# A change to a kernel

A Trainium2 kernel in raw Bass. Each change is traced through the code before it is run; then its result is given, and at the end why.

## The inputs

The reference program's inputs, by name, type and shape:

~~~text
x: float32 [16, 128, 128]
ctx_1024: float32 [16, 128, 128]
L0_xattn_w_q: float32 [128, 128]
L0_xattn_b_q: float32 [128]
L0_xattn_w_k: float32 [128, 128]
L0_xattn_b_k: float32 [128]
L0_xattn_w_v: float32 [128, 128]
L0_xattn_b_v: float32 [128]
L0_xattn_w_out: float32 [128, 128]
L0_xattn_b_out: float32 [128]
L0_ffn_router_w: float32 [16, 128]
L0_ffn_router_b: float32 [16]
L0_ffn_expert_w: float32 [16, 128, 128]
L1_xattn_gamma_x: float32 [128]
L1_xattn_beta_x: float32 [128]
L1_xattn_gamma_l: float32 [128]
L1_xattn_beta_l: float32 [128]
L1_xattn_Wq: float32 [128, 512]
L1_xattn_Wkv: float32 [128, 1024]
L1_xattn_Wo: float32 [512, 128]
L1_ffn_Wqkv: float32 [6, 128, 3072]
L1_ffn_q_scale: float32 [6, 64]
L1_ffn_k_scale: float32 [6, 64]
L1_ffn_Wo: float32 [6, 1024, 128]
L1_ffn_ln_g: float32 [6, 128]
L1_ffn_ln_b: float32 [6, 128]
L1_ffn_W1: float32 [6, 128, 682]
L1_ffn_b1: float32 [6, 682]
L1_ffn_W2: float32 [6, 341, 128]
L1_ffn_b2: float32 [6, 128]
~~~

## The kernel

This version passes the check below. Parts that the changes do not touch are left out, as marked.

~~~python
from contextlib import ExitStack
import concourse.bass as bass
from concourse import mybir
F32 = mybir.dt.float32
BF16 = mybir.dt.bfloat16
ALU = mybir.AluOpType
ACT = mybir.ActivationFunctionType
AX = mybir.AxisListType
B, S, D = 16, 128, 128
HALF = D // 2
UNITS = 4 * B
UNROLL = 8
LN_EPS = 1e-5
CREDIT = 1
A_HEADS, A_DIM = 16, 8
EXPERTS, TOP_K, MOE_EPS = 16, 6, 1e-10
C_HEADS, C_DIM = 8, 64
C_INNER = C_HEADS * C_DIM
LAYERS, L_HEADS, L_DIM, WINDOW = 6, 16, 64, 32
L_INNER = L_HEADS * L_DIM
FF = int(D * 4 * 2 / 3)
CHUNKS = [(c, min(128, FF - c)) for c in range(0, FF, 128)]
QK_SCALE = 8.0
MASKED = -1e30
K_IDENT, K_SHIFT, K_COS, K_SIN, K_COST, K_SINT, K_HEAD = 0, 128, 256, 384, 512, 640, 768
K_ALL = K_HEAD + A_HEADS
def drive(eng, stages, units, unroll, per_batch):
    depth = max(skew for skew, _ in stages)
    assert depth <= unroll and units % unroll == 0 and unroll % per_batch == 0
    def slot(first_unit, first_batch, c):
        for skew, fn in stages:
            k = c - skew
            if isinstance(first_unit, int) and not 0 <= first_unit + k < units:
                continue
            fn(first_unit + k, first_batch + k // per_batch, k % unroll)
    for c in range(unroll):
        slot(0, 0, c)
    with eng.Fori(1, units // unroll) as i:
        for c in range(unroll):
            slot(i * unroll, i * (unroll // per_batch), c)
    for c in range(depth):
        slot(units, units // per_batch, c)
def build(nc, t, out):
    with ExitStack() as ctx:
        def sb(name, shape, dt=F32):
            return ctx.enter_context(nc.sbuf_tensor(name, shape, dt))
        def sem(name):
            return ctx.enter_context(nc.semaphore(name))
        def need(eng, s, before, n):
            if isinstance(n, int):
                n = max(n, 0)
                if isinstance(before, int) and before + n <= 0:
                    return
            eng.wait_ge(s, before + n + CREDIT)
        bank = ctx.enter_context(nc.psum_tensor("bank", [128, 8, 512], F32))
        X = sb("X", [128, B, D])
        Y = sb("Y", [128, B, D])
        CTX = sb("CTX", [128, B, D])
# ... lines 59 to 133 left out
        l_qkT = sb("l_qkT", [128, 2, 512])
        l_v = sb("l_v", [128, UNROLL, 4, L_DIM + 1])
        l_oT = sb("l_oT", [128, 2, 8, 128])
        f_w1 = sb("f_w1", [128, 2 * FF])
# ... lines 138 to 156 left out
        def stage_sems(prefix, names):
            made = {n: sem(prefix + n) for n in names.split()}
            stage_all.extend(made.values())
            return made
        core = "s_done peaked sub_done exp_done turned probT_done pv_done rsum_done o_done "
# ... lines 162 to 165 left out
        c = stage_sems("c_", core + "stats ln_stat pool_ln ln_rstd n1_done stats2 ln_stat2 pool_ln2 ln_rstd2 n_done "
                 "x_turned kvT_done v_proj v_done qk_proj rot_done evac_done rope_done o_turned oT_done out_done "
                 "res_done y_copied y_stats y_stat y_pool y_rstd y_done")
        l = stage_sems("l_", core + "xin_done x_turned xs_done qk_proj v_proj rot_done sq_done ss_done pool_ss rn_done "
                 "add_done qk_done qk_turned qkT_done v_done o_turned oT_done out_done res_done")
        f = stage_sems("f_", "xs stats stat pool_st rstd n_done turned nT_done hidden gelu_done h_done out_mm yb_done "
                 "y_done")
        block = ctx.enter_context(nc.Block())
        def apart(eng):
            eng.sem_inc(passed[eng.engine], 1)
        def one(t3, b):
            return t3[:, bass.ds(b, 1), :].rearrange("p a n -> p (a n)")
# ... lines 178 to 205 left out
                def layer(n):
                    x = t["L1_ffn_" + n]
                    v = x[bass.ds(ly, 1)]
                    return v.rearrange("a b c -> (a b) c") if len(x.shape) == 3 else v.rearrange("a b -> (a b)")
# ... lines 210 to 228 left out
        FW_DMAS = 5 + 2 * len(CHUNKS) + 1
        @block.gpsimd
        def _(pool):
# ... lines 232 to 238 left out
            def rstd(dst, var, chain, n, done):
                apart(pool)
                pool.tensor_scalar(dst, var, LN_EPS, None, ALU.add).then_inc(chain, 1)
                need(pool, chain, 0, n + 1)
                pool.tensor_tensor(dst, dst, minus_half[:, 0:dst.shape[1]], ALU.pow).then_inc(done, 1)
            def a_rstd(u, b, j):
                if j % 4 == 0:
                    need(pool, a["ln_stat"], 0, b + 1)
                    rstd(ln_rs[:, 0:1], ln_mv[:, 0, 1:2], a["pool_ln"], b, a["ln_rstd"])
            def a_mask_k(u, b, j):
                g = j % 4
                need(pool, a["qk_done"], 0, b + 1)
                need(pool, a["s_done"], 0, u - 1)
                pool.tensor_tensor(a_km[:, j % 2], a_k[:, j // 4, None, :].broadcast_to([128, 4, 128]),
                                   head_of[:, 4 * g:4 * g + 4, None].broadcast_to([128, 4, 128]),
                                   ALU.mult).then_inc(a["km_done"], 1)
            pool.wait_ge(ld_const, 16)
            drive(pool, [(3, a_mask_k), (0, a_rstd)], UNITS, UNROLL, 4)
            pool.wait_ge(ld_sc, 32)
            for k, at in enumerate((K_COS, K_SIN)):
# ... lines 259 to 272 left out
            def m_rstd(u, b, j):
                need(pool, m["ln_stat"], 0, b + 1)
                rstd(ln_rs[:, j:j + 1], ln_mv[:, j, 1:2], m["pool_ln"], b, m["ln_rstd"])
            drive(pool, [(0, m_rstd)], B, 2, 1)
            def c_rstd(u, b, j):
                if j % 4 == 0:
                    need(pool, c["ln_stat"], 0, b + 1)
                    rstd(ln_rs[:, 0:2], ln_mv[:, 0:2, 1], c["pool_ln"], b, c["ln_rstd"])
            def c_rstd2(u, b, j):
                if j % 4 == 0:
                    need(pool, c["ln_stat2"], 0, b + 1)
                    rstd(ln_rs[:, 2:3], ln_mv[:, 2, 1:2], c["pool_ln2"], b, c["ln_rstd2"])
            def y_rstd(u, b, j):
                if j % 4 == 3:
                    need(pool, c["y_stat"], 0, b + 1)
                    rstd(ln_rs[:, 3:4], ln_mv[:, 3, 1:2], c["y_pool"], b, c["y_rstd"])
            drive(pool, [(0, c_rstd), (1, c_rstd2), (7, y_rstd)], UNITS, UNROLL, 4)
            with pool.Fori(0, LAYERS) as ly:
                ub = ly * UNITS
                def l_norm(u, b, j):
                    k = j % 2
                    need(pool, l["rot_done"], ub, u + 1)
                    need(pool, l["qk_turned"], ub, u - 1)
                    pool.tensor_tensor(l_qk[:, k], l_rot[:, k, 0], l_rot[:, k, 1], ALU.add).then_inc(l["add_done"], 1)
# ... lines 297 to 304 left out
                    pool.tensor_tensor(v, v, l_rn[:, k, :, None].broadcast_to([128, 8, L_DIM]),
                                       ALU.mult).then_inc(l["qk_done"], 1)
                drive(pool, [(1, l_norm)], UNITS, UNROLL, 4)
                fb = ly * 4
                pool.wait_ge(ld_fw, (ly + 1) * (16 * FW_DMAS))
# ... lines 310 to 320 left out
        def _(pe):
            def turn(s, base, u, j):
                need(pe, s["exp_done"], base, u + 1)
                need(pe, s["probT_done"], base, u)
                for h in range(4):
                    ins = pe.transpose(bank[:, 5, h * 128:(h + 1) * 128], prob[:, j % 2, h * 128:(h + 1) * 128],
                                       ident)
                ins.then_inc(s["turned"], 1)
# ... lines 329 to 336 left out
            def a_turn_x(u, b, j):
                if j % 4 == 0:
                    k = j // 4
                    need(pe, a["n_done"], 0, b + 1)
                    need(pe, a["xT_done"], 0, b)
                    pe.transpose(bank[:, 2, 0:128], n1[:, k], ident)
                    pe.transpose(bank[:, 2, 128:256], nx[:, k], ident).then_inc(a["x_turned"], 1)
            def a_project(u, b, j):
                if j % 4 == 0:
                    k = j // 4
                    need(pe, a["xT_done"], 0, b + 1)
                    need(pe, a["qk_done"], 0, b)
                    need(pe, a["v_done"], 0, b)
                    pe.matmul(bank[:, 0, 0:128], waT[:, 0], xcT[:, k, 0], start=True, stop=True)
                    pe.matmul(bank[:, 0, 128:256], waT[:, 1], xcT[:, k, 1], start=True, stop=True)
                    pe.matmul(bank[:, 1, 0:128], xcT[:, k, 1], waT[:, 2], start=True, stop=True)\
                      .then_inc(a["proj"], 1)
            def a_scores(u, b, j):
                need(pe, a["km_done"], 0, u + 1)
                need(pe, a["qk_done"], 0, b + 1)
                need(pe, a["sub_done"], 0, u - 1)
                pe.matmul(bank[:, 3 + j % 2, :], a_q[:, j // 4], a_km[:, j % 2].rearrange("p h n -> p (h n)"),
                          start=True, stop=True).then_inc(a["s_done"], 1)
            def a_pv(u, b, j):
                need(pe, a["probT_done"], 0, u + 1)
                need(pe, a["v_done"], 0, b + 1)
                need(pe, a["o_done"], 0, u)
                for h in range(4):
                    w = A_DIM + 1
                    ins = pe.matmul(bank[:, 6, h * w:(h + 1) * w], probT[:, j % 2, h * 128:(h + 1) * 128],
                                    a_v[:, j // 4, j % 4 * 4 + h, :], start=True, stop=True)
                ins.then_inc(a["pv_done"], 1)
            def a_output(u, b, j):
                if j % 4 == 3:
                    k = j // 4
                    need(pe, a["o_done"], 0, u + 1)
                    need(pe, a["res_done"], 0, b)
                    pe.transpose(bank[:, 7, 0:128], a_o[:, k], ident).then_inc(a["o_turned"], 1)
                    need(pe, a["oT_done"], 0, b + 1)
                    pe.matmul(bank[:, 7, 128:256], a_oT[:, k], waT[:, 3], start=True, stop=True)\
                      .then_inc(a["out_done"], 1)
            drive(pe, [(4, a_scores), (6, lambda u, b, j: turn(a, 0, u, j)), (2, a_turn_x), (7, a_output),
                       (6, a_pv), (2, a_project)], UNITS, UNROLL, 4)
            def m_turn(u, b, j):
                need(pe, m["n_done"], 0, b + 1)
                need(pe, m["xT_done"], 0, b)
                pe.transpose(bank[:, 2, 0:128], n1[:, j], ident).then_inc(m["turned"], 1)
            def m_logits(u, b, j):
                need(pe, m["xT_done"], 0, b + 1)
                need(pe, m["shifted"], 0, b)
                pe.matmul(bank[:, 0, 0:EXPERTS], m_xT[:, j], rwT[:], start=True, stop=True).then_inc(m["logits"], 1)
            def m_experts(u, b, j):
                need(pe, m["xT_done"], 0, b + 1)
                need(pe, m["prod_done"], 0, b)
                for q in range(4):
                    ins = pe.matmul(bank[:, 3 + q, :], m_xT[:, j],
                                    ew[:, 4 * q:4 * q + 4, :].rearrange("p e n -> p (e n)"), start=True, stop=True)
                ins.then_inc(m["experts"], 1)
            drive(pe, [(1, m_turn), (1, m_logits), (1, m_experts)], B, 2, 1)
            pe.wait_ge(ld_c, 16 * 10)
            def c_turn_x(u, b, j):
                if j % 4 == 0:
                    k = j // 4
                    need(pe, c["n_done"], 0, b + 1)
                    need(pe, c["kvT_done"], 0, b)
                    pe.transpose(bank[:, 2, 0:128], nx[:, k], ident)
                    pe.transpose(bank[:, 2, 128:256], n2[:, k], ident).then_inc(c["x_turned"], 1)
            def c_values(u, b, j):
                tile = j % 4
                if tile < 2:
                    need(pe, c["kvT_done"], 0, b + 1)
                    need(pe, c["v_done"], 0, b * 2 + tile)
                    pe.matmul(bank[:, 1, :], c_kvT[:, j // 4, tile], c_wkv[:, C_INNER:], start=True, stop=True)\
                      .then_inc(c["v_proj"], 1)
            def c_project(u, b, j):
                k, p = j // 4, j % 4
                w = slice(128 * p, 128 * p + 128)
                need(pe, c["kvT_done"], 0, b + 1)
                need(pe, c["evac_done"], 0, u)
                both = c_kvT[:, k].rearrange("p t n -> p (t n)")
                pe.matmul(bank[:, 0, 0:128], c_wq[:, w], c_kvT[:, k, 1], start=True, stop=True)
                pe.matmul(bank[:, 0, 128:384], c_wkv[:, w], both, start=True, stop=True)
                pe.matmul(bank[:, 0, 384:512], c_wks[:, w], c_kvT[:, k, 0], start=True, stop=True)\
                  .then_inc(c["qk_proj"], 1)
            def c_scores(u, b, j):
                need(pe, c["evac_done"], 0, u + 1)
                need(pe, c["rope_done"], 0, u + 1)
                need(pe, c["sub_done"], 0, u)
                for h in range(2):
                    r = slice(64 * h, 64 * h + 64)
                    ins = pe.matmul(bank[:, 3 + h, 0:256], c_q[r, j % 2], c_k[r, j % 2], start=True, stop=True)
                ins.then_inc(c["s_done"], 1)
            def c_pv(u, b, j):
                need(pe, c["probT_done"], 0, u + 1)
                need(pe, c["v_done"], 0, b * 2 + 2)
                need(pe, c["o_done"], 0, u)
                w = C_DIM + 1
                for h in range(2):
                    for tile in range(2):
                        n = h * 2 + tile
                        ins = pe.matmul(bank[:, 6, h * w:(h + 1) * w], probT[:, j % 2, n * 128:(n + 1) * 128],
                                        c_v[:, j // 4, tile, 2 * (j % 4) + h, :], start=tile == 0, stop=tile == 1)
                ins.then_inc(c["pv_done"], 1)
            def c_output(u, b, j):
                k = j // 4
                need(pe, c["o_done"], 0, u + 1)
                need(pe, c["oT_done"], 0, u)
                need(pe, c["res_done"], 0, b)
                pe.transpose(bank[:, 7, 0:128], o[:, j % 2, 0:128], ident).then_inc(c["o_turned"], 1)
                if j % 4 == 3:
                    need(pe, c["oT_done"], 0, u + 1)
                    for p in range(4):
                        ins = pe.matmul(bank[:, 7, 128:256], c_oT[:, k, p], c_wo[:, p], start=p == 0, stop=p == 3)
                    ins.then_inc(c["out_done"], 1)
            drive(pe, [(3, c_project), (3, c_values), (6, lambda u, b, j: turn(c, 0, u, j)), (4, c_scores),
                       (7, c_output), (6, c_pv), (2, c_turn_x)], UNITS, UNROLL, 4)
            with pe.Fori(0, LAYERS) as ly:
                ub, bb = ly * UNITS, ly * B
                def l_turn_x(u, b, j):
                    if j % 4 == 0:
                        need(pe, l["xin_done"], bb, b + 1)
                        need(pe, l["oT_done"], ub, u - 5)
                        need(pe, l["res_done"], bb, b - 2)
                        need(pe, l["xs_done"], bb * 2, b * 2)
                        pe.transpose(bank[:, 7, 384:512], xin[:, j // 4], ident).then_inc(l["x_turned"], 1)
                def l_project(u, b, j):
                    g = j % 4
                    w = l_w[:].rearrange("p (t n) -> p t n", t=3)
                    need(pe, l["xs_done"], bb * 2, b * 2 + 2)
                    need(pe, l["sq_done"], ub, u)
                    pe.matmul(bank[:, 0, :].rearrange("p (q n) -> p q n", q=2), xsT[:, j // 4],
                              w[:, 0:2, 256 * g:256 * g + 256], start=True, stop=True).then_inc(l["qk_proj"], 1)
                    need(pe, l["v_done"], ub, u)
                    pe.matmul(bank[:, 1, 0:256], xsT[:, j // 4], w[:, 2, 256 * g:256 * g + 256],
                              start=True, stop=True).then_inc(l["v_proj"], 1)
                def l_turn_qk(u, b, j):
                    need(pe, l["qk_done"], ub, u + 1)
                    need(pe, l["qkT_done"], ub, u)
                    for n in range(4):
                        ins = pe.transpose(bank[:, 2, n * 128:(n + 1) * 128],
                                           l_qk[:, j % 2, n * 128:(n + 1) * 128], ident)
                    ins.then_inc(l["qk_turned"], 1)
                def l_scores(u, b, j):
                    need(pe, l["qkT_done"], ub, u + 1)
                    need(pe, l["sub_done"], ub, u)
                    for r in range(2):
                        pe.matmul(bank[:, 3 + r, 0:256], ident_bf, mask_bf, start=True, stop=False,
                                  skip_group_check=True)
                    for p in range(2):
                        for r in range(2):
                            rows = slice(64 * r, 64 * r + 64)
                            ins = pe.matmul(bank[:, 3 + r, 128 * p:128 * p + 128],
                                            l_qkT[rows, j % 2, 128 * p:128 * p + 128],
                                            l_qkT[rows, j % 2, 256 + 128 * p:384 + 128 * p],
                                            start=False, stop=True, skip_group_check=True)
                    ins.then_inc(l["s_done"], 1)
                def l_pv(u, b, j):
                    need(pe, l["probT_done"], ub, u + 1)
                    need(pe, l["v_done"], ub, u + 1)
                    need(pe, l["o_done"], ub, u)
                    w = L_DIM + 1
                    for h in range(4):
                        n = h % 2 * 2 + h // 2
                        ins = pe.matmul(bank[:, 6, h * w:(h + 1) * w], probT[:, j % 2, n * 128:(n + 1) * 128],
                                        l_v[:, j, h, :], start=True, stop=True)
                    ins.then_inc(l["pv_done"], 1)
                def l_turn_o(u, b, j):
                    r = j % 4
                    need(pe, l["o_done"], ub, u + 1)
                    need(pe, l["oT_done"], ub, u)
                    need(pe, l["res_done"], bb, b)
                    turned = b + (r + 5) // 4 + 1
                    if isinstance(turned, int):
                        turned = min(turned, B)
                    need(pe, l["xs_done"], bb * 2, turned * 2)
                    for p in range(2):
                        ins = pe.transpose(bank[:, 7, p * 128:(p + 1) * 128], o[:, j % 2, p * 128:(p + 1) * 128],
                                           ident)
                    ins.then_inc(l["o_turned"], 1)
                def l_output(u, b, j):
                    if j % 4 == 3:
                        need(pe, l["oT_done"], ub, u + 1)
                        turned = b + 3
                        if isinstance(turned, int):
                            turned = min(turned, B)
                        need(pe, l["xs_done"], bb * 2, turned * 2)
                        for p in range(8):
                            ins = pe.matmul(bank[:, 7, 256:384], l_oT[:, j // 4, p], l_wo[:, p],
                                            start=p == 0, stop=p == 7)
                        ins.then_inc(l["out_done"], 1)
                pe.wait_ge(ld_lw, (ly + 1) * 32)
                drive(pe, [(1, l_project), (3, l_turn_qk), (5, lambda u, b, j: turn(l, ub, u, j)), (3, l_scores),
                           (6, l_turn_o), (0, l_turn_x), (5, l_pv), (6, l_output)], UNITS, UNROLL, 4)
                fb = ly * 4
                need(pe, l["res_done"], 0, (ly + 1) * B)
                pe.wait_ge(ld_fw, (ly + 1) * (16 * FW_DMAS))
                def f_shift(g):
                    v = bank[:, 0, :].rearrange("p (a n) -> p a n", a=4)
                    yg = Y[:, 4 * g:4 * g + 4, :]
                    need(pe, f["n_done"], 0, fb + g)
                    pe.matmul(v[:, :, 0:HALF], ident, yg[:, :, 0:HALF], start=True, stop=True)
                    pe.matmul(v[:, :, HALF:], shift_t, yg[:, :, HALF:], start=True, stop=True).then_inc(f["xs"], 1)
                def f_turn(g):
                    need(pe, f["n_done"], 0, fb + g + 1)
                    need(pe, f["nT_done"], 0, fb + g)
                    for n in range(4):
                        ins = pe.transpose(bank[:, 2, n * 128:(n + 1) * 128], f_n[:, n], ident)
                    ins.then_inc(f["turned"], 1)
                def f_hidden(g, k):
                    c0, n = CHUNKS[k]
                    i = len(CHUNKS) * g + k
                    need(pe, f["nT_done"], 0, fb + g + 1)
                    need(pe, f["h_done"], ly * 12, i - 1)
                    at = 3 + i % 2 * 2
                    pe.matmul(bank[0:n, at, :], f_w1[:, FF + c0:FF + c0 + n], f_nT[:, g % 2], start=True, stop=True)
                    pe.matmul(bank[0:n, at + 1, :], f_w1[:, c0:c0 + n], f_nT[:, g % 2], start=True, stop=True)\
                      .then_inc(f["hidden"], 1)
                def f_out(g):
                    need(pe, f["h_done"], 0, ly * 12 + 3 * g + 3)
                    need(pe, f["y_done"], 0, fb + g)
                    for q in range(4):
                        for k, (c0, n) in enumerate(CHUNKS):
                            ins = pe.matmul(bank[:, 7, q * 128:(q + 1) * 128], f_h[0:n, g % 2, k, q * 128:(q + 1) * 128],
                                            f_w2[0:n, k, :], start=k == 0, stop=k == len(CHUNKS) - 1)
                    ins.then_inc(f["out_mm"], 1)
                f_shift(0)
                f_turn(0)
                for g in range(4):
                    f_hidden(g, 0)
                    if g < 3:
                        f_shift(g + 1)
                    f_hidden(g, 1)
                    if g < 3:
                        f_turn(g + 1)
                    f_hidden(g, 2)
                    f_out(g)
        @block.scalar
        def _(act):
            def exp(s, base, u, j, scale):
                need(act, s["sub_done"], base, u + 1)
                need(act, s["turned"], base, u - 1)
                act.activation(prob[:, j % 2, :], sm[:, j % 2, :], ACT.Exp, scale=scale).then_inc(s["exp_done"], 1)
            def copy_prob(s, base, u, j):
                need(act, s["turned"], base, u + 1)
                need(act, s["pv_done"], base, u - 1)
                act.activation(probT[:, j % 2, :], bank[:, 5, :], ACT.Copy).then_inc(s["probT_done"], 1)
            for s in stage_all:
                act.sem_inc(s, CREDIT)
            act.wait_ge(w_turned, 1)
            act.activation(waT[:].rearrange("p a n -> p (a n)"), bank[:, 2, :], ACT.Copy)
            act.activation(rwT[:], bank[:, 1, 0:EXPERTS], ACT.Copy).then_inc(w_copied, 1)
            def a_copy_x(u, b, j):
                if j % 4 == 0:
                    need(act, a["x_turned"], 0, b + 1)
                    need(act, a["proj"], 0, b - 1)
                    act.activation(xcT[:, j // 4].rearrange("p a n -> p (a n)"), bank[:, 2, 0:256], ACT.Copy)\
                       .then_inc(a["xT_done"], 1)
            def a_copy_qk(u, b, j):
                if j % 4 == 0:
                    k = j // 4
                    need(act, a["proj"], 0, b + 1)
                    need(act, a["s_done"], 0, u - 4)
                    need(act, a["km_done"], 0, u - 4)
                    act.activation(a_q[:, k], bank[:, 0, 0:128], ACT.Identity, bias=a_bq[:])
                    act.activation(a_k[:, k], bank[:, 0, 128:256], ACT.Identity, bias=a_bk[:])\
                       .then_inc(a["qk_done"], 1)
            def a_copy_o(u, b, j):
                if j % 4 == 3:
                    need(act, a["o_turned"], 0, b + 1)
                    need(act, a["out_done"], 0, b)
                    act.activation(a_oT[:, j // 4], bank[:, 7, 0:128], ACT.Copy).then_inc(a["oT_done"], 1)
            act.wait_ge(ld_a, 16 * 8)
            drive(act, [(6, lambda u, b, j: copy_prob(a, 0, u, j)), (2, a_copy_x), (7, a_copy_o),
                        (2, a_copy_qk), (4, lambda u, b, j: exp(a, 0, u, j, A_DIM ** -0.5))], UNITS, UNROLL, 4)
            def m_copy_x(u, b, j):
                need(act, m["turned"], 0, b + 1)
                need(act, m["experts"], 0, b - 1)
                act.activation(m_xT[:, j], bank[:, 2, 0:128], ACT.Copy).then_inc(m["xT_done"], 1)
            def m_exp(u, b, j):
                need(act, m["shifted"], 0, b + 1)
                need(act, m["gate_done"], 0, b - 1)
                act.activation(m_e[:, j], m_lg[:, j], ACT.Exp, accum_out=m_es[:, j]).then_inc(m["exp_done"], 1)
            drive(act, [(1, m_copy_x), (1, m_exp)], B, 2, 1)
            act.wait_ge(ld_c, 16 * 10)
            def c_copy_x(u, b, j):
                if j % 4 == 0:
                    k = j // 4
                    need(act, c["x_turned"], 0, b + 1)
                    need(act, c["qk_proj"], 0, u - 4)
                    need(act, c["v_proj"], 0, b * 2 - 2)
                    for tile in range(2):
                        ins = act.activation(c_kvT[:, k, tile], bank[:, 2, tile * 128:(tile + 1) * 128], ACT.Identity,
                                             bias=c_g[:, 2 * tile + 1:2 * tile + 2],
                                             scale=c_g[:, 2 * tile:2 * tile + 1])
                    ins.then_inc(c["kvT_done"], 1)
            def c_copy_v(u, b, j):
                tile = j % 4
                if tile < 2:
                    need(act, c["v_proj"], 0, b * 2 + tile + 1)
                    need(act, c["pv_done"], 0, u - tile - 4)
                    act.activation(c_v[:, j // 4, tile, :, 0:C_DIM],
                                   bank[:, 1, :].rearrange("p (h n) -> p h n", n=C_DIM), ACT.Copy)\
                       .then_inc(c["v_done"], 1)
            def c_copy_qk(u, b, j):
                need(act, c["qk_proj"], 0, u + 1)
                need(act, c["rot_done"], 0, u + 1)
                need(act, c["s_done"], 0, u - 1)
                act.activation(c_q[:, j % 2], bank[:, 0, 0:128], ACT.Copy, scale=C_DIM ** -0.5)
                act.activation(c_k[:, j % 2, 128:256], bank[:, 0, 256:384], ACT.Copy).then_inc(c["evac_done"], 1)
            def c_copy_o(u, b, j):
                need(act, c["o_turned"], 0, u + 1)
                need(act, c["out_done"], 0, b)
                act.activation(c_oT[:, j // 4, j % 4], bank[:, 7, 0:128], ACT.Copy).then_inc(c["oT_done"], 1)
            drive(act, [(3, c_copy_qk), (3, c_copy_v), (6, lambda u, b, j: copy_prob(c, 0, u, j)), (7, c_copy_o),
                        (2, c_copy_x), (4, lambda u, b, j: exp(c, 0, u, j, 1.0))], UNITS, UNROLL, 4)
            with act.Fori(0, LAYERS) as ly:
                ub, bb = ly * UNITS, ly * B
                def l_copy_x(u, b, j):
                    if j % 4 == 0:
                        k = j // 4
                        need(act, l["x_turned"], bb, b + 1)
                        need(act, l["v_proj"], ub, u - 4)
                        act.activation(xsT[0:HALF, k], bank[0:HALF, 7, 384:512], ACT.Copy).then_inc(l["xs_done"], 1)
                        act.activation(xsT[HALF:, k, 1:], bank[HALF:, 7, 384:511], ACT.Copy).then_inc(l["xs_done"], 1)
                def l_copy_v(u, b, j):
                    need(act, l["v_proj"], ub, u + 1)
                    need(act, l["pv_done"], ub, u - 7)
                    act.activation(l_v[:, j, :, 0:L_DIM],
                                   bank[:, 1, 0:256].rearrange("p (h n) -> p h n", n=L_DIM), ACT.Copy)\
                       .then_inc(l["v_done"], 1)
                def l_square(u, b, j):
                    need(act, l["rot_done"], ub, u + 1)
                    need(act, l["ss_done"], ub, u)
                    act.activation(l_sq[:], bank[:, 0, :], ACT.Square).then_inc(l["sq_done"], 1)
                def l_copy_qk(u, b, j):
                    need(act, l["qk_turned"], ub, u + 1)
                    need(act, l["s_done"], ub, u - 1)
                    act.activation(l_qkT[:, j % 2], bank[:, 2, :], ACT.Copy).then_inc(l["qkT_done"], 1)
                def l_copy_o(u, b, j):
                    g = j % 4
                    need(act, l["o_turned"], ub, u + 1)
                    need(act, l["out_done"], bb, b)
                    act.activation(l_oT[:, j // 4, 2 * g:2 * g + 2].rearrange("p a n -> p (a n)"),
                                   bank[:, 7, 0:256], ACT.Copy).then_inc(l["oT_done"], 1)
                drive(act, [(1, l_copy_v), (3, l_copy_qk), (5, lambda u, b, j: copy_prob(l, ub, u, j)),
                            (1, l_square), (6, l_copy_o), (0, l_copy_x),
                            (3, lambda u, b, j: exp(l, ub, u, j, QK_SCALE))], UNITS, UNROLL, 4)
                fb = ly * 4
                act.wait_ge(ld_fw, (ly + 1) * (16 * FW_DMAS))
                def f_copy_n(g):
                    need(act, f["turned"], 0, fb + g + 1)
                    need(act, f["hidden"], ly * 12, 3 * (g - 1))
                    act.activation(f_nT[:, g % 2], bank[:, 2, :], ACT.Identity, bias=f_g[:, 1:2],
                                   scale=f_g[:, 0:1]).then_inc(f["nT_done"], 1)
                def f_gelu(g, k):
                    n = CHUNKS[k][1]
                    i = len(CHUNKS) * g + k
                    need(act, f["hidden"], 0, ly * 12 + i + 1)
                    need(act, f["h_done"], ly * 12, i - 1)
                    act.activation(f_ge[0:n, i % 2], bank[0:n, 3 + i % 2 * 2, :], ACT.Gelu,
                                   bias=f_b1[0:n, 1, k:k + 1]).then_inc(f["gelu_done"], 1)
                f_copy_n(0)
                for g in range(4):
                    f_gelu(g, 0)
                    f_gelu(g, 1)
                    if g < 3:
                        f_copy_n(g + 1)
                    f_gelu(g, 2)
        @block.vector
        def _(dve):
            def normalise(dst, src, k, done):
                dve.tensor_scalar(dst, src, ln_mv[:, k, 0:1], ln_rs[:, k:k + 1], ALU.subtract, ALU.mult)\
                   .then_inc(done, 1)
            def shift_scores(s, base, u, j, scores, blocks):
                k, (_, p, q, w) = j % 2, scores.shape
                need(dve, s["s_done"], base, u + 1)
                dve.tensor_reduce(peak[:, k, 0:blocks], scores, AX.X, ALU.max).then_inc(s["peaked"], 1)
                need(dve, s["exp_done"], base, u - 1)
                need(dve, s["peaked"], base, u + 1)
                peaks = peak[:, k, 0:blocks].rearrange("p (a b) -> p a b", a=p)[:, :, :, None]
                dve.tensor_tensor(sm[:, k].rearrange("p (a b n) -> p a b n", a=p, b=q), scores,
                                  peaks.broadcast_to([128, p, q, w]), ALU.subtract).then_inc(s["sub_done"], 1)
            def divide(s, base, u, j, heads, width, dst):
                ov = bank[:, 6, 0:heads * (width + 1)].rearrange("p (h n) -> p h n", h=heads)
                need(dve, s["pv_done"], base, u + 1)
                dve.reciprocal(rsum[:, j % 2, 0:heads], ov[:, :, width]).then_inc(s["rsum_done"], 1)
                need(dve, s["rsum_done"], base, u + 1)
                dve.tensor_tensor(dst, ov[:, :, 0:width], rsum[:, j % 2, 0:heads, None]
                                  .broadcast_to([128, heads, width]), ALU.mult).then_inc(s["o_done"], 1)
            dve.wait_ge(ld_x, 16)
            dve.wait_ge(ld_ctx, 16)
            dve.wait_ge(ld_a, 16 * 8)
            dve.wait_ge(preset, 1)
            def a_stats(u, b, j):
                if j % 4 == 0:
                    need(dve, a["x_turned"], 0, b - 1)
                    dve.tensor_scalar(nx[:, j // 4], one(CTX, b), 1.0, None, ALU.mult)
                    dve.bn_stats(ln_st[:, 0], one(X, b)).then_inc(a["stats"], 1)
                    need(dve, a["stats"], 0, b + 1)
                    apart(dve)
                    dve.bn_aggr(ln_mv[:, 0], ln_st[:, 0]).then_inc(a["ln_stat"], 1)
            def a_norm(u, b, j):
                if j % 4 == 0:
                    need(dve, a["ln_rstd"], 0, b + 1)
                    normalise(n1[:, j // 4], one(X, b), 0, a["n_done"])
            def a_values(u, b, j):
                if j % 4 == 0:
                    need(dve, a["proj"], 0, b + 1)
                    need(dve, a["pv_done"], 0, u - 4)
                    dve.tensor_tensor(a_v[:, j // 4, :, 0:A_DIM],
                                      bank[:, 1, 0:128].rearrange("p (h n) -> p h n", n=A_DIM),
                                      a_bv[:].rearrange("p (h n) -> p h n", n=A_DIM), ALU.add).then_inc(a["v_done"], 1)
            def a_shift(u, b, j):
                shift_scores(a, 0, u, j, bank[:, 3 + j % 2, :].rearrange("p (a b n) -> p a b n", a=1, b=4), 4)
            def a_divide(u, b, j):
                g = j % 4
                if g == 0:
                    need(dve, a["o_turned"], 0, b - 1)
                divide(a, 0, u, j, 4, A_DIM,
                       a_o[:, j // 4, 32 * g:32 * g + 32].rearrange("p (h n) -> p h n", n=A_DIM))
            def a_residual(u, b, j):
                if j % 4 == 3:
                    k = j // 4
                    need(dve, a["out_done"], 0, b + 1)
                    dve.tensor_tensor(a_y[:, k], bank[:, 7, 128:256], a_bo[:], ALU.add).then_inc(a["biased"], 1)
                    need(dve, a["biased"], 0, b + 1)
                    dve.tensor_tensor(one(X, b), one(X, b), a_y[:, k], ALU.add).then_inc(a["res_done"], 1)
            drive(dve, [(0, a_stats), (4, a_shift), (6, a_divide), (1, a_norm), (2, a_values), (8, a_residual)],
                  UNITS, UNROLL, 4)
            need(dve, a["res_done"], 0, B)
            dve.wait_ge(ld_m, 48)
            def m_stats(u, b, j):
                dve.bn_stats(ln_st[:, j], one(X, b)).then_inc(m["stats"], 1)
                need(dve, m["stats"], 0, b + 1)
                apart(dve)
                dve.bn_aggr(ln_mv[:, j], ln_st[:, j]).then_inc(m["ln_stat"], 1)
            def m_norm(u, b, j):
                need(dve, m["ln_rstd"], 0, b + 1)
                normalise(n1[:, j], one(X, b), j, m["n_done"])
            def m_shift(u, b, j):
                n = b * 2
                need(dve, m["logits"], 0, b + 1)
                dve.tensor_tensor(m_lg[:, j], bank[:, 0, 0:EXPERTS], rb[:], ALU.add).then_inc(m["lg_chain"], 1)
                need(dve, m["lg_chain"], 0, n + 1)
                apart(dve)
                dve.max(m_top[:], m_lg[:, j]).then_inc(m["lg_chain"], 1)
                need(dve, m["lg_chain"], 0, n + 2)
                dve.tensor_scalar(m_lg[:, j], m_lg[:, j], m_top[:, 0:1], None, ALU.subtract).then_inc(m["shifted"], 1)
# ... lines 785 to 787 left out
                def link(ins):
                    ins.then_inc(m["g_chain"], 1)
                    n[0] = n[0] + 1
                    need(dve, m["g_chain"], 0, n[0])
                    apart(dve)
# ... lines 793 to 807 left out
            def m_combine(u, b, j):
# ... lines 809 to 822 left out
                dve.tensor_tensor(one(X, b), one(X, b), m_acc[:], ALU.add).then_inc(m["res_done"], 1)
            drive(dve, [(2, m_gates), (0, m_stats), (1, m_norm), (2, m_combine), (1, m_shift)], B, 2, 1)
            need(dve, m["res_done"], 0, B)
            dve.wait_ge(ld_const, 16)
            def c_stats(u, b, j):
                if j % 4 == 0:
                    dve.bn_stats(ln_st[:, 0], one(X, b))
                    dve.bn_stats(ln_st[:, 1], one(CTX, b)).then_inc(c["stats"], 1)
                    need(dve, c["stats"], 0, b + 1)
                    apart(dve)
                    dve.bn_aggr(ln_mv[:, 0], ln_st[:, 0])
                    dve.bn_aggr(ln_mv[:, 1], ln_st[:, 1]).then_inc(c["ln_stat"], 1)
            def c_norm(u, b, j):
                if j % 4 == 0:
                    k = j // 4
                    need(dve, c["x_turned"], 0, b - 1)
                    need(dve, c["ln_rstd"], 0, b + 1)
                    dve.tensor_scalar(nx[:, k], one(CTX, b), ln_mv[:, 1, 0:1], ln_rs[:, 1:2], ALU.subtract,
                                      ALU.mult)
                    normalise(n1[:, k], one(X, b), 0, c["n1_done"])
                    need(dve, c["n1_done"], 0, b + 1)
                    dve.bn_stats(ln_st[:, 2], n1[:, k]).then_inc(c["stats2"], 1)
                    need(dve, c["stats2"], 0, b + 1)
                    apart(dve)
                    dve.bn_aggr(ln_mv[:, 2], ln_st[:, 2]).then_inc(c["ln_stat2"], 1)
            def c_norm2(u, b, j):
                if j % 4 == 0:
                    need(dve, c["ln_rstd2"], 0, b + 1)
                    normalise(n2[:, j // 4], n1[:, j // 4], 2, c["n_done"])
            def c_rotate(u, b, j):
                k = j % 2
                need(dve, c["qk_proj"], 0, u + 1)
                dve.tensor_tensor(c_r[:, k, 0], bank[:, 0, 128:256], cos_t, ALU.mult)
                dve.tensor_tensor(c_r[:, k, 1], bank[:, 0, 384:512], sin_t, ALU.mult).then_inc(c["rot_done"], 1)
                need(dve, c["rot_done"], 0, u + 1)
                need(dve, c["s_done"], 0, u - 1)
                dve.tensor_tensor(c_k[:, k, 0:128], c_r[:, k, 0], c_r[:, k, 1], ALU.add).then_inc(c["rope_done"], 1)
            def c_shift(u, b, j):
                shift_scores(c, 0, u, j, bank[:, 3:5, 0:256].rearrange("p a (b n) -> p a b n", b=1), 2)
            def c_divide(u, b, j):
                need(dve, c["o_turned"], 0, u - 1)
                divide(c, 0, u, j, 2, C_DIM, o[:, j % 2, 0:128].rearrange("p (h n) -> p h n", n=C_DIM))
            def c_residual(u, b, j):
                if j % 4 == 3:
                    k = j // 4
                    need(dve, c["out_done"], 0, b + 1)
                    dve.tensor_tensor(one(X, b), one(X, b), bank[:, 7, 128:256], ALU.add).then_inc(c["res_done"], 1)
                    need(dve, c["res_done"], 0, b + 1)
                    dve.tensor_scalar(c_x[:, k], one(X, b), 1.0, None, ALU.mult).then_inc(c["y_copied"], 1)
                    need(dve, c["y_copied"], 0, b + 1)
                    dve.bn_stats(ln_st[:, 3], c_x[:, k]).then_inc(c["y_stats"], 1)
                    need(dve, c["y_stats"], 0, b + 1)
                    apart(dve)
                    dve.bn_aggr(ln_mv[:, 3], ln_st[:, 3]).then_inc(c["y_stat"], 1)
            def y_norm(u, b, j):
                if j % 4 == 3:
                    need(dve, c["y_rstd"], 0, b + 1)
                    normalise(one(Y, b), c_x[:, j // 4], 3, c["y_done"])
            drive(dve, [(3, c_rotate), (2, c_norm2), (4, c_shift), (6, c_divide), (7, c_residual),
                        (0, c_stats), (1, c_norm), (8, y_norm)], UNITS, UNROLL, 4)
            need(dve, c["y_done"], 0, B)
            dve.wait_ge(tables, 1)
            with dve.Fori(0, LAYERS) as ly:
                ub, bb = ly * UNITS, ly * B
                def table(k):
                    return l_tab[:, bass.ds(ly, 1), k].rearrange("p a q n -> p (a q) n")
                def l_copy_in(u, b, j):
                    if j % 4 == 0:
                        need(dve, l["x_turned"], bb, b - 1)
                        dve.tensor_scalar(xin[:, j // 4], one(Y, b), 1.0, None, ALU.mult).then_inc(l["xin_done"], 1)
                def l_rotate(u, b, j):
                    k = j % 2
                    need(dve, l["add_done"], ub, u - 1)
                    need(dve, l["qk_proj"], ub, u + 1)
                    shape = [128, 2, 4, L_DIM]
                    dve.tensor_tensor(l_rot[:, k, 0].rearrange("p (q h n) -> p q h n", q=2, h=4),
                                      bank[:, 0, :].rearrange("p (q h n) -> p q h n", q=2, h=4),
                                      table(0)[:, :, None, :].broadcast_to(shape), ALU.mult)
                    shape = [128, 2, 4, 2, L_DIM // 2]
                    dve.tensor_tensor(
                        l_rot[:, k, 1].rearrange("p (q h s n) -> p q h s n", q=2, h=4, s=2),
                        bank[:, 0, :].rearrange("p (q h s n) -> p q h s n", q=2, h=4, s=2)[:, :, :, ::-1, :],
                        table(1).rearrange("p q (s n) -> p q s n", s=2)[:, :, None].broadcast_to(shape),
                        ALU.mult).then_inc(l["rot_done"], 1)
                def l_sum_squares(u, b, j):
                    k = j % 2
                    need(dve, l["sq_done"], ub, u + 1)
                    need(dve, l["pool_ss"], ub, u - 1)
                    dve.tensor_reduce(l_ss[:, k], l_sq[:].rearrange("p (h n) -> p h n", n=L_DIM), AX.X, ALU.add)\
                       .then_inc(l["ss_done"], 1)
                def l_shift(u, b, j):
                    shift_scores(l, ub, u, j, bank[:, 3:5, 0:256].rearrange("p a (b n) -> p a b n", b=2), 4)
                def l_divide(u, b, j):
                    need(dve, l["o_turned"], ub, u - 1)
                    divide(l, ub, u, j, 4, L_DIM, o[:, j % 2].rearrange("p (h n) -> p h n", n=L_DIM))
                def l_residual(u, b, j):
                    if j % 4 == 3:
                        need(dve, l["out_done"], bb, b + 1)
                        dve.tensor_tensor(one(Y, b), one(Y, b), bank[:, 7, 256:384], ALU.add).then_inc(l["res_done"], 1)
                need(dve, f["y_done"], 0, ly * 4)
                drive(dve, [(0, l_copy_in), (1, l_rotate), (3, l_shift), (1, l_sum_squares), (5, l_divide),
                            (6, l_residual)], UNITS, UNROLL, 4)
                fb = ly * 4
                dve.wait_ge(ld_fw, (ly + 1) * (16 * FW_DMAS))
                def f_stats(g):
                    need(dve, f["xs"], 0, fb + g + 1)
                    v = bank[:, 0, :].rearrange("p (a n) -> p a n", a=4)
                    apart(dve)
                    for q in range(4):
                        ins = dve.bn_stats(f_st[:, q], v[:, q])
                    ins.then_inc(f["stats"], 1)
                    need(dve, f["stats"], 0, fb + g + 1)
                    apart(dve)
                    for q in range(4):
                        ins = dve.bn_aggr(f_mv[:, q], f_st[:, q])
                    ins.then_inc(f["stat"], 1)
                def f_norm(g):
                    v = bank[:, 0, :].rearrange("p (a n) -> p a n", a=4)
                    need(dve, f["rstd"], 0, fb + g + 1)
                    need(dve, f["turned"], 0, fb + g)
                    for q in range(4):
                        ins = dve.tensor_scalar(f_n[:, q], v[:, q], f_mv[:, q, 0:1], f_rs[:, q:q + 1],
                                                ALU.subtract, ALU.mult)
                    ins.then_inc(f["n_done"], 1)
                def f_gated(g, k):
                    n = CHUNKS[k][1]
                    i = len(CHUNKS) * g + k
                    need(dve, f["gelu_done"], 0, ly * 12 + i + 1)
                    need(dve, f["out_mm"], fb, g - 1)
                    dve.scalar_tensor_tensor(f_h[0:n, g % 2, k], bank[0:n, 4 + i % 2 * 2, :], f_b1[0:n, 0, k:k + 1],
                                             f_ge[0:n, i % 2], ALU.add, ALU.mult).then_inc(f["h_done"], 1)
                def f_residual(g):
                    yg = Y[:, 4 * g:4 * g + 4, :].rearrange("p a n -> p (a n)")
                    need(dve, f["out_mm"], 0, fb + g + 1)
                    need(dve, f["yb_done"], 0, fb + g + 1)
                    dve.tensor_tensor(yg, yg, bank[:, 7, :], ALU.add).then_inc(f["y_done"], 1)
                f_stats(0)
                f_norm(0)
                for g in range(4):
                    f_gated(g, 0)
                    if g < 3:
                        f_stats(g + 1)
                        f_norm(g + 1)
                    f_gated(g, 1)
                    f_gated(g, 2)
                    f_residual(g)
            need(dve, f["y_done"], 0, LAYERS * 4)
            for g in range(4):
                s = slice(4 * g, 4 * g + 4)
                dve.tensor_tensor(X[:, s, :], X[:, s, :], Y[:, s, :], ALU.add).then_inc(summed, 1)
_INS = ["x", "ctx_1024", "L0_xattn_w_q", "L0_xattn_b_q", "L0_xattn_w_k", "L0_xattn_b_k", "L0_xattn_w_v",
        "L0_xattn_b_v", "L0_xattn_w_out", "L0_xattn_b_out", "L0_ffn_router_w", "L0_ffn_router_b",
        "L0_ffn_expert_w", "L1_xattn_gamma_x", "L1_xattn_beta_x", "L1_xattn_gamma_l", "L1_xattn_beta_l",
        "L1_xattn_Wq", "L1_xattn_Wkv", "L1_xattn_Wo", "L1_ffn_Wqkv", "L1_ffn_q_scale", "L1_ffn_k_scale",
        "L1_ffn_Wo", "L1_ffn_ln_g", "L1_ffn_ln_b", "L1_ffn_W1", "L1_ffn_b1", "L1_ffn_W2", "L1_ffn_b2"]
def constants():
    import numpy as np
    from concourse import mybir as _mybir
    f = np.float32
    const = np.zeros((128, K_ALL), f)
    const[:, K_IDENT:K_IDENT + 128] = np.eye(128)
    const[:, K_SHIFT:K_SHIFT + 128] = np.eye(128, k=1)
    half = np.arange(0, L_DIM, 2, dtype=f)
    inv = f(1.0) / f(10000.0) ** (half / f(L_DIM))
    t = np.arange(S, dtype=f)
    freqs = t[:, None] * inv[None, :]
    freqs = np.concatenate([freqs, freqs], -1)
# ... lines 990 to 996 left out
    const[:, K_COST:K_COST + 128] = np.tile(np.cos(freqs).T, (2, 1))
    const[:, K_SINT:K_SINT + 128] = np.tile((np.sin(freqs) * sign).T, (2, 1))
# ... lines 999 to 1003 left out
def kernel(**inputs):
# ... lines 1005 to 1011 left out
    for name, a in given.items():
        arrays[f"in_{name}_dram"] = a
        args[name] = nc.dram_tensor(f"in_{name}_dram", a.shape, _mybir.dt.from_np(a.dtype),
                                    kind="ExternalInput").ap()
    out = nc.dram_tensor("out_0_dram", (B, S, D), F32, kind="ExternalOutput").ap()
# ... lines 1017 to 1020 left out
~~~

## The check

Each version is built for the chip and then run in the instruction-level simulator with its race detector on. The run must end, and the outputs must be finite and agree with the reference within bounds. A version can fail by a data race, a semaphore race, a deadlock, NaN or inf, wrong values, a read of memory that it has not written, or a refusal by the build. The simulator fills memory that was never written with NaN and refuses most reads of bytes that still belong to an earlier tile.

## Change 1, to the kernel above

~~~diff
--- before.py
+++ after.py
@@ -464,6 +464,7 @@
                     w = l_w[:].rearrange("p (t n) -> p t n", t=3)
                     need(pe, l["xs_done"], bb * 2, b * 2 + 2)
                     need(pe, l["sq_done"], ub, u)
+                    need(pe, l["rot_done"], ub, u)
                     pe.matmul(bank[:, 0, :].rearrange("p (q n) -> p q n", q=2), xsT[:, j // 4],
                               w[:, 0:2, 256 * g:256 * g + 256], start=True, stop=True).then_inc(l["qk_proj"], 1)
                     need(pe, l["v_done"], ub, u)
@@ -525,8 +526,8 @@
                                             start=p == 0, stop=p == 7)
                         ins.then_inc(l["out_done"], 1)
                 pe.wait_ge(ld_lw, (ly + 1) * 32)
-                drive(pe, [(1, l_project), (3, l_turn_qk), (5, lambda u, b, j: turn(l, ub, u, j)), (3, l_scores),
-                           (6, l_turn_o), (0, l_turn_x), (5, l_pv), (6, l_output)], UNITS, UNROLL, 4)
+                drive(pe, [(5, lambda u, b, j: turn(l, ub, u, j)), (4, l_scores), (3, l_turn_qk), (6, l_turn_o),
+                           (5, l_pv), (6, l_output), (0, l_turn_x), (1, l_project)], UNITS, UNROLL, 4)
                 fb = ly * 4
                 need(pe, l["res_done"], 0, (ly + 1) * B)
                 pe.wait_ge(ld_fw, (ly + 1) * (16 * FW_DMAS))
@@ -665,7 +666,7 @@
                                    bank[:, 1, 0:256].rearrange("p (h n) -> p h n", n=L_DIM), ACT.Copy)\
                        .then_inc(l["v_done"], 1)
                 def l_square(u, b, j):
-                    need(act, l["rot_done"], ub, u + 1)
+                    need(act, l["qk_proj"], ub, u + 1)
                     need(act, l["ss_done"], ub, u)
                     act.activation(l_sq[:], bank[:, 0, :], ACT.Square).then_inc(l["sq_done"], 1)
                 def l_copy_qk(u, b, j):
@@ -678,9 +679,9 @@
                     need(act, l["out_done"], bb, b)
                     act.activation(l_oT[:, j // 4, 2 * g:2 * g + 2].rearrange("p a n -> p (a n)"),
                                    bank[:, 7, 0:256], ACT.Copy).then_inc(l["oT_done"], 1)
-                drive(act, [(1, l_copy_v), (3, l_copy_qk), (5, lambda u, b, j: copy_prob(l, ub, u, j)),
-                            (1, l_square), (6, l_copy_o), (0, l_copy_x),
-                            (3, lambda u, b, j: exp(l, ub, u, j, QK_SCALE))], UNITS, UNROLL, 4)
+                drive(act, [(5, lambda u, b, j: copy_prob(l, ub, u, j)), (3, l_copy_qk), (6, l_copy_o),
+                            (4, lambda u, b, j: exp(l, ub, u, j, QK_SCALE)), (0, l_copy_x),
+                            (1, l_square), (1, l_copy_v)], UNITS, UNROLL, 4)
                 fb = ly * 4
                 act.wait_ge(ld_fw, (ly + 1) * (16 * FW_DMAS))
                 def f_copy_n(g):
@@ -920,8 +921,8 @@
                         need(dve, l["out_done"], bb, b + 1)
                         dve.tensor_tensor(one(Y, b), one(Y, b), bank[:, 7, 256:384], ALU.add).then_inc(l["res_done"], 1)
                 need(dve, f["y_done"], 0, ly * 4)
-                drive(dve, [(0, l_copy_in), (1, l_rotate), (3, l_shift), (1, l_sum_squares), (5, l_divide),
-                            (6, l_residual)], UNITS, UNROLL, 4)
+                drive(dve, [(4, l_shift), (0, l_copy_in), (5, l_divide), (6, l_residual), (1, l_rotate),
+                            (1, l_sum_squares)], UNITS, UNROLL, 4)
                 fb = ly * 4
                 dve.wait_ge(ld_fw, (ly + 1) * (16 * FW_DMAS))
                 def f_stats(g):
~~~

### Trace

1. The hunks in order:
 - `l_project` gains `need(pe, l["rot_done"], ub, u)` before its bank 0 matmul.
 - PE's layer `drive` is reordered. `l_scores` moves from skew 3 to 4, and `l_project` and `l_turn_x` go last. Banks 0 to 7 are touched.
 - `l_square` waits on `qk_proj` instead of `rot_done`. It reads bank 0 and writes `l_sq`.
 - ACT's `drive` is reordered, with `exp` moving from skew 3 to 4 (`prob`, `sm`).
 - DVE's `drive` is reordered, with `l_shift` moving from skew 3 to 4 and placed first (`peak`, `sm`, banks 3 and 4).

2. The added PE wait. `l_rotate(u)` increments `rot_done` once per unit, so `need(..., ub, u)` is satisfied by units 0..u-1. With layer 0 at u=0 it asks for the credit alone. At u=5 it asks for 6, which is credit plus rotates 0..4. At u=63 it asks for 64 plus `ub`. `ub = ly * 64` matches 64 increments per layer. Before, `sq_done` implied `rot_done`. That implication leaves with the square's wait, and the new line restores write-after-read protection for DVE's reads of bank 0. PE cannot overwrite bank 0 early.

3. Can the new orders deadlock? One slot c:
 - PE: turn(c-5), scores(c-4), turn_qk(c-3), turn_o(c-6), pv(c-5), output(c-6), turn_x(c), project(c-1).
 - ACT: copy_prob(c-5), copy_qk(c-3), copy_o(c-6), exp(c-4), copy_x(c), square(c-1), copy_v(c-1).
 - DVE: shift(c-4), copy_in(c), divide(c-5), residual(c-6), rotate(c-1), sum_squares(c-1).

 turn(c-5) needs exp(c-5), done in slot c-1. scores(c-4) needs copy_qk(c-4) and sub(c-5), both in slot c-1. shift(c-4) then has its scores, and exp(c-4) has its sub. pv(c-5) needs copy_prob(c-5), first on ACT and fed by turn(c-5). output(c-6) needs copy_o(c-6), which stands before exp on ACT and needs turn_o(c-6), earlier on PE. project needs square and rotate (c-2), both earlier. rotate and square (c-1) follow project, and sum_squares follows square. Pool's `l_norm` at unit c-1 needs `qk_turned` for c-3, available in slot c. Part of `l_norm` is left out; its visible waits fit. The graph of a middle slot has no cycle.

4. First and last trips. At c=0 only turn_x(0), copy_x(0) and copy_in(0) run; copy_in feeds turn_x, which feeds copy_x. At c=1 project(0), rotate(0), square(0), copy_v(0) and norm(0) start. The tail runs six slots, the depth being unchanged at 6, and `turned = min(turned, B)` caps the `xs_done` wait at 32 increments. In a middle slot turn_o(c-6) wants batch (c-1)//4 copied, which happened at slot c-1 or sooner. output for batch b stands at slot 4b+9 and wants batch b+2, turned in slot 4b+8. Moving output ahead of turn_x is therefore harmless.

5. Bank 7: does turn_x(b), now later in its slot, meet another reader? It waits for `oT_done` count 4b-5, so copy_o up to unit 4b-6 has ended, and PE issued that turn_o earlier in the same slot. turn_o(4b-5), in slot 4b+1, asks for batch b's `xs_done`. output(b-2) does too, so residual(b-2) cannot read bank 7 during copy_x(b). Reader against reader is ordered here by existing waits.

6. Two-slot buffers under skew 4. copy_qk(u) into `l_qkT[:, j % 2]` waits for `s_done` count u-1, so scores(u-2) has finished. `sm[:, j % 2]` is rewritten after exp(u-2) by `need(dve, s["exp_done"], base, u - 1)`. `prob` is guarded by `turned` u-1. Banks 3 and 4 are guarded by `sub_done` u. `l_v` has eight slots and waits for `pv_done` u-7, exactly unit u-8. All hold whatever the skew.

7. The square's moved wait. Do square(u) and rotate(u) have any order left? The lines are `need(act, l["qk_proj"], ub, u + 1)` and `need(act, l["ss_done"], ub, u)`, then `act.activation(l_sq[:], bank[:, 0, :], ACT.Square)`. On DVE, `need(dve, l["qk_proj"], ub, u + 1)`, then two `tensor_tensor` reads of `bank[:, 0, :]`. For u=0 both open at `qk_proj` = 2, credit plus one. `ss_done` asks only the credit; `add_done` on DVE asks nothing of this unit either.

8. Could `ss_done` order them in a middle trip? At u=5 it means sum_squares(4) ended. DVE issues that before rotate(5), so it places square(5) after something preceding rotate(5), not after rotate(5). In the other direction, rotate(5) waits for `add_done` count 4 and `qk_proj`, neither derived from square(5). sum_squares(5) waits for `sq_done` but comes after rotate on DVE. At u=63 it is the same. The two reads of bank 0, all 128 partitions and 512 columns, are unordered and released by one increment.

9. Is read against read harmful? The Trainium skill's PSUM page says two engines on one bank and quadrant at the same time raise a collision, ScalarE reading with VectorE reading included, even at disjoint columns; colliding readers mostly get wrong data. The old `rot_done` wait closed this, as `c_copy_qk` does with its own `rot_done` wait on bank 0. The `rot_done` wait added on PE separates only the next write from the readers. The suspicion stands.

10. Remaining places: `l_sq` is single and rewritten after `ss_done` u, so it is safe. `l_rot` is guarded by `add_done` u-1. Bank 0 in the FFN part is written after `l["res_done"]`, which DVE increments after all its rotates, and sum_squares has by then consumed every square.

11. Weighing: orders, counts and buffers close without deadlock or stale values. The one fault is the concurrent ACT and DVE access to bank 0 in layer 0's first unit, with nothing ordering it on any schedule. The forecast is a PSUM bank conflict reported as a data race; the remaining doubt is whether the detector treats two reads as a conflict.

Verdict before the run: it fails with a data race (chance of passing: 27 in 100).

### Result

The version failed with a data race.

~~~text
PsumBankConflict: PSUM bank conflict (core 0): DVE READ(bank) and the earlier Activation READ(bank) both use PSUM bank 0, partitions 0-31, and nothing orders them: the earlier instruction is Activation instruction #613 and engine DVE is only synchronized with Activation instructions through #612.
Prior Instruction I-3439 : ACT Activation wait:S[l_ss_done]>=R[Activation_tmp_3430] out=[dt.float32@l_sq_set:[[512, 128], [1, 512]]] in=[dt.float32@bank_set:[[4096, 128], [1, 512]], 0, 1, 0] func=ActivationFunctionType.Square  update:S[l_sq_done]++1
Current Instruction I-5077 : DVE TensorTensor out=[dt.float32@l_rot_set:[[2048, 128], [1, 512]]] in=[dt.float32@bank_set:[[4096, 128], [1, 512]], dt.float32@l_tab_set:R[DVE_tmp_5082][[1536, 128], [64, 2], [0, 4], [1, 64]]] op=AluOpType.mult 
~~~

## Trying a fix

Steps 7 to 9 found this fault: Activation #613, I-3439, is `l_square`; I-5077 is the first `l_rotate` read of bank 0. DVE reaches only #612. The moved wait caused it; a wait on `sq_done` in `l_rotate` restores order while keeping the early square.

~~~diff
--- before.py
+++ after.py
@@ -895,4 +895,5 @@
                     k = j % 2
                     need(dve, l["add_done"], ub, u - 1)
+                    need(dve, l["sq_done"], ub, u + 1)
                     need(dve, l["qk_proj"], ub, u + 1)
                     shape = [128, 2, 4, L_DIM]
~~~

Both `l_rotate` reads now follow square(u), and square(u+1) waits through `qk_proj` for PE's `rot_done` wait, so every pair of readers is ordered. The new risk is a cycle: square(c-1) needs project(c-1) and earlier ACT work, whose visible DVE needs in that slot, shift, copy_in and divide, precede rotate. The count u + 1 matches `l_sum_squares`. The left-out Pool lines and a second fault hidden by the first leave some doubt. Chance of passing: 87 in 100.

The patched version passed the check.

The run confirms that the wait in `l_rotate` removes the conflict and that the left-out Pool lines hide no deadlock. It cures the fault and keeps the whole change; the square and the rotate of one unit do not overlap. The forecast's divide is no need of that slot: `need(pe, l["o_done"], ub, u)` in `l_pv` asks only for divide(c-6). The patched version was not run on a chip.

## Why change 1 failed

Two engines may not use one PSUM bank and quadrant at the same time, reads against reads included; the Trainium skill's PSUM page gives the rule, and the check enforces it. In the kernel before the change `need(act, l["rot_done"], ub, u + 1)` in `l_square` put the square after the rotate.

On a chip, reads that overlap would be harmed too: the page measures a collision error and mostly wrong data for them.

The trace in hindsight. The verdict before the run was right, and steps 7 to 9 decided it. Recounted: `qk_proj` reaches 2 for u=0 with the credit; `ss_done` at u=5 covers sum_squares 0 to 4; `add_done` at u=5 asks for 4 adds; the added `rot_done` wait at u=5 asks for 6. The result settles step 11's doubt: the detector does treat two reads of one bank as a conflict. Step 11 names only layer 0's first unit, but step 8 shows the same pair unordered in later units. Step 3 leaned in part on `l_norm`, whose body is partly left out. The failing run did not test its deadlock question; the patched version ran to the end with the same stage orders and one wait more.

To carry over. When a wait between two engines that read the same PSUM bank and quadrant is replaced by a wait on their common producer, check that something still orders the two readers; a write-after-read wait on the next matmul does not.
